# A change to a kernel

A Trainium2 kernel in Tile. Each change is traced through the code before it is run; then its result is given, and at the end why.

## The inputs

From the reference program:

~~~python
kernel_name = 'mk_adaln_ffn_d1_seqx_r2_178a76'
~~~

The reference program's inputs, by name, type and shape:

~~~text
x: float32 [2, 2048, 512]
cond_1024: float32 [2, 512]
L0_cond_weight: float32 [512, 512]
L0_ffn_gate_w: float32 [2, 512]
L0_ffn_w1: float32 [2, 512, 2048]
L0_ffn_b1: float32 [2, 2048]
L0_ffn_w2: float32 [2, 2048, 512]
L0_ffn_b2: float32 [2, 512]
L0_ffn_sw1: float32 [512, 2048]
L0_ffn_sb1: float32 [2048]
L0_ffn_sw2: float32 [2048, 512]
L0_ffn_sb2: float32 [512]
~~~

## The kernel

This version passes the check below. Parts that the changes do not touch are left out, as marked.

~~~python
import math
from contextlib import ExitStack
import concourse.bass as bass
import concourse.tile as tile
from concourse import mybir
from concourse.bass import ts
from concourse._compat import with_exitstack
F32 = mybir.dt.float32
I32 = mybir.dt.int32
AF = mybir.ActivationFunctionType
ALU = mybir.AluOpType
@with_exitstack
# ... lines 13 to 27 left out
):
    nc = tc.nc
    P = 128
    D, N = xT.shape
# ... lines 32 to 35 left out
    KD = D // P
    K2 = KD // 2
    T = 512
# ... lines 39 to 45 left out
    U = 2 * T
    NU = N // U
    NLARGE = NU - 1
    MID = NLARGE * U
# ... lines 50 to 59 left out
    box = {}
    const = ctx.enter_context(tc.tile_pool(name="const", bufs=1))
    wpool = ctx.enter_context(tc.tile_pool(name="wpool", bufs=3))
    work = ctx.enter_context(tc.tile_pool(name="work", bufs=1))
    dram = ctx.enter_context(tc.tile_pool(name="dram", bufs=1, space=bass.MemoryType.DRAM))
    psum = ctx.enter_context(tc.tile_pool(name="psum", bufs=4, space=bass.MemoryType.PSUM))
    def bank(tag, name):
        return psum.tile([P, T], F32, tag=tag, name=name)
    def io(name, shape=None):
        return work.tile(shape or [P, D], F32, tag="io", name=name, bufs=4)
    zs_all = work.tile([P, 7, K2, T], F32, tag="zs", name="zs_all")
    B11, T1, T2, T4, B21, B22, B12 = range(7)
    def zslot(i, W=T):
        return zs_all[:, i].rearrange("p k w -> p (k w)")[:, : K2 * W].rearrange("p (k w) -> p k w", k=K2)
    zD = dram.tile([N + P, D], F32, name="zD")
    zTD = [dram.tile([P, KD, U], F32, name=f"zTD{u}") for u in range(NU)]
# ... lines 76 to 80 left out
    LV = ("A11", "A12", "A22", "S1", "S2", "S3", "S4")
# ... lines 82 to 88 left out
    cw_sb = wpool.tile([P, KD, D], F32, tag="w2", name="cw_sb")
# ... lines 90 to 92 left out
    def load_xT(u, queue=nc.sync):
        xt[u] = work.tile([P, KD, U], F32, tag=f"h{u % 2}", name=f"xt{u}")
# ... lines 95 to 98 left out
    xt[0] = work.tile([P, KD, U], F32, tag="h0", name="xt0")
# ... lines 100 to 117 left out
    for _ in range(9):
# ... lines 119 to 125 left out
    before = const.tile([P, P], F32, name="before")
# ... lines 127 to 142 left out
    def sums(o, a11, a12, a21, a22):
# ... lines 144 to 152 left out
    cws = work.tile([P, B, KD, D], F32, tag="O", name="cws")
# ... lines 154 to 159 left out
    def sums0(b, tile):
        sums([tile[:, i] for i in range(4)], *halves(cws[:, b]))
        return tile
    modulate(0, (slice(0, half),))
    cwS = {0: wpool.tile([P, 4, K2, K2 * P], F32, tag="w2", name="cwS0")}
    cw2 = wpool.tile([P, KD, D], F32, tag="w2", name="cw2")
    dd = const.tile([P, KD, B], F32, name="dd")
    bsum = const.tile([P, KD], F32, name="bsum")
    def modulation_parts():
# ... lines 169 to 174 left out
        vr = work.tile([P, D], F32, tag="zrow", name="vr", bufs=2)
# ... lines 176 to 194 left out
    gdiff = work.tile([P, D], F32, tag="zrow", name="gdiff", bufs=2)
    def split_twice(todo):
        steps, held = [], {}
        def job(i, load, q, keep_sums, keep, keep_parts, then):
            def group(x, y):
                sums([y[:, : x(0, 0).shape[1], n] for n in range(4)],
# ... lines 201 to 203 left out
                    held[i] = wpool.tile([P, 4, D], F32, tag="w2", name="jobr")
                    load(held[i])
                return held[i]
            def first():
# ... lines 208 to 210 left out
                S = held["S"] = [
                    work.tile([P, 2, 2, D // 2], F32, tag="cs", name=f"jobs{l}", bufs=2) for l in range(2)
                ]
                a, b = slice(0, D // 2), slice(D // 2, D)
                sums([S[l // 2][:, l % 2] for l in range(4)],
# ... lines 216 to 219 left out
            def of_sums(l):
                S = held["S"][l]
                if l == 0:
                    y = work.tile([P, 2, 4, P], F32, tag="zp", name="y0")
                else:
                    y = work.tile([P, 2, 4, P], F32, tag="cr", name="y1", bufs=2)
                group(lambda k, m: S[:, :, k, ts(m, P)], y)
                keep(3 + 2 * l, 2, y)
            def of_blocks(l0):
                r = held[i]
                if l0 == 0:
                    y = work.tile([P, 2, 4, P], F32, tag="cr", name="yb", bufs=2)
                else:
                    y = work.tile([P, 1, 4, P], F32, tag="zrow", name="yc", bufs=2)
                rj = r.rearrange("p (j k) d -> p j k d", k=2)
                if l0 == 0:
                    part = lambda k, m, to=D // 2: rj[:, :, k, m * P : to]
                    n = 2
                else:
                    part = lambda k, m, to=D: rj[:, 1:2, k, D // 2 + m * P : to]
# ... lines 240 to 243 left out
            steps.append((4, first))
            steps.append((2.5, lambda: of_blocks(0)))
            steps.append((1.5, lambda: of_blocks(2)))
            if then:
                steps.append((4, lambda: then(q, held[i])))
            steps.append((2.5, lambda: of_sums(0)))
            steps.append((2.5, lambda: of_sums(1)))
        loads = []
        for i, j in enumerate(todo):
            job(i, *j)
        return loads[0], steps
    def job_w1(e, q):
# ... lines 256 to 263 left out
        def keep_parts(l0, n, x):
            to = w1E[e, q, :, l0 : l0 + n]
            nc.sync.dma_start(to[:, :, 0], x(0, 0)[:, :, :P])
            nc.sync.dma_start(to[:, :, 5:7].rearrange("p l m h -> p l (m h)"), x(1, 0))
# ... lines 268 to 279 left out
    def zeros_add(e, q, r):
        if q == 0:
            part[e] = work.tile([P, D], F32, tag="zrow", name=f"part{e}", bufs=2)
# ... lines 283 to 302 left out
    def split_hooks(n, wait):
        begin_first, steps = split_twice([split_jobs.pop(0) for _ in range(n)])
        total = sum(c for c, _ in steps)
        slots = 2 * (H2 - 1) - 2
        state = [0, 0.0]
        def step():
            for f in zero_late[:]:
                zero_late.remove(f)
# ... lines 311 to 315 left out
            while steps and state[1] + steps[0][0] / 2 <= upto:
                cost, f = steps.pop(0)
                state[1] += cost
                f()
        hooks = {c: [step] for c in range(H2 - 1)}
        hooks.update({("in", c): [step] for c in range(H2 - 1)})
        return hooks
# ... lines 323 to 325 left out
    def rows_of(u, j, tag="pa"):
        pt = bank(tag, f"pt{u}_{j}")
        for k in range(KD):
            nc.tensor.transpose(pt[:, ts(k, P)], zt[u][:, k, ts(j, P)], ident)
        zr = io(f"zr{u}_{j}")
        nc.scalar.copy(zr, pt)
        junk = work.tile([P, D], F32, tag="zp", name=f"junk{u}_{j}")
        c = u * (U // P) + j
        nc.vector.scalar_tensor_tensor(
            junk, zr, 1.0, gdiff, ALU.mult, ALU.mult, accum_out=score[:, c : c + 1],
        )
        nc.gpsimd.dma_start(zD[ts(c, P), :], zr)
    def z_sums(W=T, now=True):
        z = [zslot(i, W) for i in range(7)]
        steps = [
# ... lines 341 to 343 left out
        if now:
            for f in steps:
                f()
        return steps
    def quarter_sums(t, x):
        Q = x.shape[2] // 2
# ... lines 350 to 355 left out
        for slot, k, t in ((B11, 0, 0), (B21, K2, 0), (B22, K2, T), (B12, 0, T))[which]:
            nc.gpsimd.dma_start(zslot(slot), zTD[u][:, k : k + K2, t : t + T])
    lo, hi, t0, t1 = slice(0, K2), slice(K2, KD), slice(0, T), slice(T, U)
    def z_unit(u):
        b = u * U // (N // B)
        x_ = xt[u]
        z_ = zt[u] = work.tile([P, KD, U], F32, tag=f"h{2 + u % 2}", name=f"zt{u}")
# ... lines 363 to 366 left out
        x1, x2, x4 = (
            work.tile([P, K2, T], F32, tag=tag, name=f"x{i}_{u}", bufs=2)
            for i, tag in ((1, "cr"), (2, "cr"), (4, "cs"))
        )
        def product(tag, j, a, x, ps=None):
            start = ps is None
            if rows:
                rows_of(u - 1, rows.pop(0), "po" if j in (6, 7, 4, 3) else "pa")
# ... lines 375 to 383 left out
        def temps(tag):
            return [work.tile([P, T], F32, tag=tag, name=f"z{tag}{u}_{i}", bufs=2) for i in range(K2)]
# ... lines 386 to 388 left out
        p1 = product("po", 1, a11, x11)
        for i in range(K2):
            nc.scalar.copy(c1[i], p1[i])
# ... lines 392 to 394 left out
        if u == 0:
            modulate(0, (slice(half, D),))
            nc.vector.tensor_add(s1, a21, a22)
            sub_(x1, x12, x11)
            sub_(s2, s1, a11)
            sub_(s3, a11, a21)
            sub_(x2, x22, x1)
            sub_(x12, x22, x12)
            sub_(s4, a12, s2)
            sub_(x4, x21, x2)
        else:
            sub_(x1, x12, x11)
            sub_(x2, x22, x1)
            sub_(x12, x22, x12)
            sub_(x4, x21, x2)
        product("po", 2, a12, x21, p1)
        def rest1():
            for i in range(K2):
                scaled(z_[:, i, t0], p1[i], i)
        def rest5(p5):
            for i in range(K2):
                nc.vector.tensor_add(z_[:, K2 + i, t1], p5[i], u3[i])
                scaled(z_[:, K2 + i, t1], z_[:, K2 + i, t1], K2 + i)
        if u == 0:
            p5 = product("po", 5, s1, x1)
            next(modulation)
        p6 = product("pa", 6, s2, x2)
        for i in range(K2):
            nc.vector.tensor_add(u2[i], p6[i], c1[i])
# ... lines 424 to 426 left out
        p7 = product("pa", 7, s3, x12)
        for i in range(K2):
            nc.vector.tensor_add(u3[i], p7[i], u2[i])
        if u == 0:
            next(modulation)
        if u == NU - 1:
            z_sums()
            first[0][1]()
        if u > 0:
            p5 = product("po", 5, s1, x1)
        rest5(p5)
        if u == 0:
            modulate(1)
        if u == NU - 1:
            first[1][1]()
        if u == 1:
            cwS[1] = sums0(1, wpool.tile([P, 4, K2, K2 * P], F32, tag="w2", name="cwS1"))
        p4 = product("pa", 4, a22, x4)
        for i in range(K2):
            nc.vector.tensor_add(z_[:, K2 + i, t0], p4[i], u3[i])
            scaled(z_[:, K2 + i, t0], z_[:, K2 + i, t0], K2 + i)
        nc.gpsimd.dma_start(zTD[u][:, :, t0], z_[:, :, t0])
        product("po", 3, s4, x22, p5)
        for i in range(K2):
            nc.vector.tensor_add(z_[:, i, t1], p5[i], u2[i])
            scaled(z_[:, i, t1], z_[:, i, t1], i)
        nc.gpsimd.dma_start(zTD[u][:, :, t1], z_[:, :, t1])
        for j in rows:
            rows_of(u - 1, j)
# ... lines 456 to 462 left out
    def pair_blocks(wa, wb):
        at = {
            "A11": (wa, 0), "S1": (wa, 2), "S2": (wa, 4), "S3": (wa, 6),
            "A12": (wb, 0), "A22": (wb, 2), "S4": (wb, 4),
        }
        return {l: w[:, i : i + K2] for l, (w, i) in at.items()}
    def made_of(a1, keep=None):
        def made(c):
            wa, wb = pair_tiles(f"m_{c}")
            a21 = work.tile([P, K2, P], F32, tag="hs", name=f"a21_{c}", bufs=2)
# ... lines 473 to 477 left out
            def make():
                sums([w[l] for l in LV[3:]], w["A11"], w["A12"], a21, w["A22"])
                if keep is not None:
                    to = keep(c)
                    nc.gpsimd.dma_start(to[:, 2:8], wa[:, 2:8])
                    nc.gpsimd.dma_start(to[:, 12:14], wb[:, 4:6])
# ... lines 484 to 487 left out
    for c in range(H2):
        for at, k, half_ in ((0, 0, 0), (8, K2, 0), (10, K2, H2)):
            copies.append((s1W[c, :, at : at + 2], shared_a1(c + half_)[:, k : k + K2, :]))
# ... lines 491 to 497 left out
    first = []
    for u in range(NU):
        if u == NU - 1:
            first += [made(c) for c in range(2)]
        z_unit(u)
        if u + 2 < NU:
# ... lines 504 to 515 left out
    def sort_parts():
# ... lines 517 to 566 left out
        box["tab"] = tab_i
        yield
        def step(acc, r, at, by, name):
            jump = small(name, [P, NB])
            nc.vector.tensor_scalar(jump, r, at, by, ALU.is_ge, ALU.mult)
            nc.vector.tensor_add(acc, acc, jump)
        def line(name, of, by, plus):
            v = small(name)
            nc.vector.tensor_scalar(v, of, by, plus, ALU.mult, add)
# ... lines 576 to 581 left out
        by = line("by0", ua, -1.0, float(MID + T))
        nc.vector.tensor_sub(by, by, tb)
        step(pos0, r0, ua, by, "j0")
        at = small("at1")
        nc.vector.tensor_add(at, ua, tb)
        step(pos0, r0, at, line("by1", pc2, -1.0, 2.0 * P), "j1")
# ... lines 588 to 590 left out
        at = line("at2", ua, -1.0, float(MID))
        step(pos, r1, at, tb, "j2")
        at3 = line("at3", at, 1.0, float(T))
# ... lines 594 to 624 left out
        box["idx"] = idx
# ... lines 626 to 632 left out
    def run_late(n, ahead=2):
        begin_late(n)
        for _ in range(min(n, len(late))):
            late.pop(0)[0]()
        begin_late(ahead)
    def unit(name, W, src, bias, row, hooks, after):
        V = 2 * W
        def half_bank(tag, name):
            return bank(tag, name)[:, :W]
        weights, a2, d2, first_ws, split, split1 = src
        h11, h22, h12 = (
            work.tile([P, H2, W], F32, tag=f"h{i}", name=f"h{i}{name}") for i in (0, 1, 3)
        )
        h21 = None
        def end_before(part):
            nonlocal h21
            for f in box.get("tail", ((), ()))[part]:
# ... lines 650 to 652 left out
            h21 = work.tile([P, H2, W], F32, tag="h2", name=f"h2{name}")
        Q = W // 2
        def quarter(x):
            return x.rearrange("p k w -> p (k w)").rearrange("p (c q) -> p c q", q=Q)
        places = [quarter(zslot(i, W)) for i in range(7)]
        class Operand:
            def __init__(self, x, at):
                left, right = slice(0, Q), slice(Q, W)
                b11, b12, b21, b22 = x[:, :H4, left], x[:, :H4, right], x[:, H4:, left], x[:, H4:, right]
                t1, t2, t4 = (places[i] for i in at[:3])
                t3 = places[at[3]] if len(at) > 3 else b12
                self.of = {"a11": b11, "S1": t1, "S2": t2, "S3": t3, "a22": t4, "a12": b21, "S4": b22}
                self.sums = [
                    lambda: nc.vector.tensor_sub(t1, b12, b11),
                    lambda: nc.vector.tensor_sub(t2, b22, t1),
                    lambda: nc.vector.tensor_sub(t3, b22, b12),
                    lambda: nc.vector.tensor_sub(t4, b21, t2),
                ]
        if split is not None:
            x1 = Operand(h11, (0, 1, 3, 2))
        def layer1_once():
            ws = list(first_ws) + [weights(c) for c in range(len(first_ws), 2)]
            class Pair:
                def __init__(self, c):
                    self.c, self.w = c, ws[c][0]
                    self.s1, self.u2, self.u3 = (
                        work.tile([P, W], F32, tag=tag, name=f"{tag}{name}_{c}", bufs=2)
                        for tag in ("s1", "u2", "u3")
                    )
                    self.b1 = half_bank("pa", f"p1{name}_{c}")
                def product(self, ps, l, zi, start=False):
                    for k in range(K2):
                        nc.tensor.matmul(
                            ps, self.w[l][:, k, :], zslot(zi, W)[:, k, :],
# ... lines 687 to 691 left out
                def p1(self):
                    self.product(self.b1, "A11", B11, True)
# ... lines 694 to 696 left out
                def p2(self):
                    self.product(self.b1, "A12", B21)
                    self.relu(h11[:, self.c, :], self.b1, 0)
                def p5(self):
                    self.b5 = half_bank("po", f"p5{name}_{self.c}")
                    self.product(self.b5, "S1", T1, True)
                def p6(self):
                    self.product(self.b1, "S2", T2)
                    nc.scalar.copy(self.u2, self.b1)
                def p7(self):
                    self.product(self.b1, "S3", B12)
                    nc.scalar.copy(self.u3, self.b1)
                def c22(self):
                    nc.vector.tensor_add(h22[:, self.c, :], self.b5, self.u3)
                def p4(self):
                    self.product(self.b1, "A22", T4)
                    self.relu(h21[:, self.c, :], self.b1, 1)
                def end(self):
                    self.relu(h12[:, self.c, :], h12[:, self.c, :], 0)
                    self.relu(h22[:, self.c, :], h22[:, self.c, :], 1)
                def p3(self):
                    self.product(self.b5, "S4", B22)
                    nc.vector.tensor_add(h12[:, self.c, :], self.b5, self.u2)
            before, ended = None, []
            for c in range(H2):
                if c == 0:
                    ws[0][1]()
                if c + 1 < H2:
                    ws[c + 1][1]()
                pair = Pair(c)
                pair.p1()
                if c == 0:
                    end_before(0)
                if c < H2 - 1:
                    pair.p5()
# ... lines 732 to 737 stand in the diff
                    before.p2()
                    for f in hooks.get(("in", c), ()):
                        f()
                    pair.p6()
                    before.p3()
                    pair.p7()
                    pair.p5()
                    pair.c22()
                else:
                    pair.p6()
                    if c == 0:
                        end_before(1)
                    for f in hooks.get(("in", c), ()):
                        f()
                    if before:
                        before.p3()
                        before.p2()
                    pair.p7()
                    pair.c22()
                if len(ws) < min(c + 3, H2):
# ... lines 758 to 760 left out
                if c > 1:
                    ended.pop(0)()
                for f in hooks.get(c, ()):
                    f()
                ended.append(pair.end)
                before = pair
            before.p4()
            if split is not None:
                for f in x1.sums:
                    f()
            before.p3()
            for f in ended:
                f()
        def layer1_twice():
            def plan(j):
                return [
                    ("A11", B11, h11, None), ("S2", T2, h12, h11), ("S3", B12, h21, h12), ("S1", T1, h22, None),
                    ("A12", B21, h11, h11), ("A22", T4, h21, h21), ("S4", B22, h12, h12),
                ][j]
            steps = [(j, g) for j in range(7) for g in range(2)]
            ws = list(first_ws)
            wb_later = []
            def load(n):
                j, g = steps[n]
# ... lines 785 to 794 left out
            class Operand1:
                def __init__(self, j, t=None):
                    x = zslot(plan(j)[1], W)
                    b11, b12, b21, b22 = x[:, 0, :Q], x[:, 0, Q:], x[:, 1, :Q], x[:, 1, Q:]
                    if t is None:
                        t = work.tile([P, 4, Q], F32, tag="cr", name=f"t{name}_{j}", bufs=2)
                        quarter_sums(t, x)
                    t1, t2, t3, t4 = (t[:, i] for i in range(4))
                    self.of = {"a11": b11, "S1": t1, "S2": t2, "S3": t3, "a22": t4, "a12": b21, "S4": b22}
            plus = nc.vector.tensor_add
            adds, relus, later = [], [], []
            class Step:
                def __init__(self, n, x):
                    self.n, self.x = n, x
                    j, self.g = self.j, _ = steps[n]
                    self.w = ws[n]
                    self.o = quarters(plan(j)[2], self.g)
                    self.base = None if plan(j)[3] is None else quarters(plan(j)[3], self.g)
                    self.s1, self.u2, self.u3 = (
                        work.tile([P, W], F32, tag=tag, name=f"{tag}{name}_{n}", bufs=2)
# ... lines 815 to 817 left out
                def product(self, ps, m, start=False):
                    k = PARTS.index(m)
                    w = self.w[k // 4]
                    for i in range(2):
                        nc.tensor.matmul(
                            halves_of(ps)[:, i], w[:, i, k % 4], self.x.of[m],
# ... lines 824 to 830 left out
                        plus(self.o[i], halves_of(b), halves_of(u))
                def p1(self):
                    self.product(self.b1, "a11", True)
                    nc.scalar.copy(self.s1, self.b1)
                def p2(self):
                    self.product(self.b1, "a12")
                    if self.base:
                        plus(self.o[0], halves_of(self.b1), self.base[0])
                    else:
                        nc.scalar.copy(self.o[0], halves_of(self.b1))
                def p5(self):
                    self.b5 = bank("po", f"S1{name}_{self.n}")
                    self.product(self.b5, "S1", True)
                def p6(self):
                    self.product(self.b1, "S2")
                    nc.scalar.copy(self.u2, self.b1)
                def p7(self):
                    self.product(self.b1, "S3")
                    nc.scalar.copy(self.u3, self.b1)
                    self.out2(3, self.b5, self.u3)
                def p4(self):
                    self.product(self.b1, "a22")
                    if self.base:
                        t = work.tile([P, W], F32, tag="cs", name=f"c{name}_{self.n}", bufs=2)
                        nc.scalar.copy(t, self.b1)
                        plus(self.o[2], halves_of(t), self.base[2])
                    else:
                        nc.scalar.copy(self.o[2], halves_of(self.b1))
                    nc.scalar.copy(self.b1, self.s1)
                def p3(self):
                    self.product(self.b5, "S4")
                    self.out2(1, self.b5, self.u2)
                def end(self):
                    g = self.g
                    relus.extend(later)
                    later.clear()
                    done = {3: (h22, 1), 4: (h11, 0), 5: (h21, 1), 6: (h12, 0)}.get(self.j)
                    if self.j == 3:
                        for o, x in ((h12, h22), (h22, h21)):
                            for m in range(2):
                                at = slice(m * H4 + 2 * g, m * H4 + 2 * g + 2)
                                adds.append(lambda o=o[:, at], x=x[:, at]: plus(o, o, x))
                    if done:
                        now = [] if self.j == 4 else later
                        h, half = done
                        for c in (2 * g, 2 * g + 1, H4 + 2 * g, H4 + 2 * g + 1):
                            now.append(lambda c=c: nc.scalar.activation(
                                h[:, c, :], h[:, c, :], AF.Relu,
                                bias=bias[:, c + half * H2 : c + half * H2 + 1], scale=1.0,
                            ))
                        if self.j == 4:
                            relus[:0] = now
            beside = [hooks.get(k, ()) for c in range(H2) for k in (("in", c), c)]
            state = [0, 0]
            def more():
                state[0] += 1
                upto = min(len(beside), len(beside) * state[0] // (2 * len(steps) - 2))
# ... lines 888 to 891 left out
            def give(todo, n):
                for _ in range(min(n, len(todo))):
                    todo.pop(0)()
            first_sums = z_sums(W, False)
            x = Operand1(0, box.pop("t"))
            before = None
            for n, (j, g) in enumerate(steps):
                if 2 < n + 2 < len(steps):
                    load(n + 2)
                step = Step(n, x)
                step.p1()
                if n == 0:
                    end_before(0)
                step.p5()
                if before:
                    before.p4()
                step.p6()
                if n == 0:
                    end_before(1)
                give(relus, 2)
                give(adds, 2)
                more()
                if n == 0:
                    give(first_sums, 2)
                if n == len(steps) - 1:
                    before.p3()
                    step.p7()
                    before.p2()
                else:
                    if before:
                        before.p3()
                        before.p2()
                    step.p7()
                give(wb_later, 1)
                give(relus, 2 if n < len(steps) - 1 else 0)
                give(adds, 2)
                if n == 0:
                    give(first_sums, 2)
                else:
                    run_late(1)
                if g == 1:
                    x = x_next
                elif j < 6:
                    x_next = Operand1(j + 1)
                if before:
                    before.end()
                if n >= len(steps) - 3:
# ... lines 939 to 950 stand in the diff
            layer1_once()
        run_late(len(late))
        o_t = work.tile([P, KD, V], F32, tag="O", name=f"o{name}")
        lo, hi, t0, t1 = slice(0, K2), slice(K2, KD), slice(0, W), slice(W, V)
        o11, o12, o21, o22 = o_t[:, lo, t0], o_t[:, lo, t1], o_t[:, hi, t0], o_t[:, hi, t1]
        def at(name):
            for f in hooks.get(name, ()):
                f()
        left, right = slice(0, D // 2), slice(D // 2, D)
        def layer2_once():
            def product(tag, j, wsrc, h, ps=None):
                w = wpool.tile([P, H2, D // 2], F32, tag="w2", name=f"w2{name}_{j}")
                for k, part in enumerate(wsrc):
                    n = H2 // len(wsrc)
                    nc.sync.dma_start(w[:, k * n : (k + 1) * n], part)
                start = ps is None
                if start:
                    ps = [half_bank(tag, f"q{j}{name}_{i}") for i in range(K2)]
                for c in range(H2):
                    for i in range(K2):
# ... lines 971 to 975 left out
            def block_sums(o, x0, x1):
                for c in range(0, H2, 2):
                    nc.vector.tensor_sub(o[:, c : c + 2, :], x0[:, c : c + 2, :], x1[:, c : c + 2, :])
# ... lines 979 to 987 left out
            at("m0")
            block_sums(h11, h12, h11)
            q3 = product("pa", 3, d2(3), h22)
            for i in range(K2):
                nc.scalar.copy(o12[:, i], q3[i])
            product("po", 2, [a2(1)[:, :, left]], h21, q1)
            for i in range(K2):
                nc.scalar.activation(o11[:, i], q1[i], AF.Identity, bias=row[:, i : i + 1], scale=1.0)
            block_sums(h12, h22, h12)
            at("m1")
            block_sums(h22, h22, h11)
            q7 = product("pa", 7, d2(2), h12)
            block_sums(h21, h21, h22)
            q6 = product("po", 6, d2(1), h22)
            at("m2")
            tt(o21, q6, o22)
            nc.vector.tensor_add(o12, o12, o21)
            tt(o21, q7, o21)
            q5 = product("po", 5, d2(0), h11)
            at("m3")
            stt(o22, q5, row[:, K2:], o21)
            stt(o12, q5, row[:, :K2], o12)
            q4 = product("pa", 4, [a2(1)[:, :, right]], h21)
            at("m4")
            stt(o21, q4, row[:, K2:], o21)
        def parts(l):
            if l[0] == "S":
                k0, k1 = d2(int(l[1]) - 1)
            else:
                blocks = a2(int(l[2]) - 1)[:, :, right if l == "A22" else left]
                k0, k1 = blocks[:, :H4, :], blocks[:, H4:, :]
            return k0[:, :, :P], k1, split(LV.index(l))
        def layer2_twice():
            c1, c2 = (work.tile([P, K2, W], F32, tag="cr", name=f"c{i}{name}", bufs=2) for i in range(2))
            places.append(quarter(c1))
            def difference(o, x0, x1):
                return [
                    lambda c=c: nc.vector.tensor_sub(o[:, c : c + 2, :], x0[:, c : c + 2, :], x1[:, c : c + 2, :])
                    for c in range(0, H2, 2)
                ]
            x3, x2 = Operand(h22, (4, 5, 6, 7)), Operand(h21, (0, 1, 2, 3))
            x5, x7 = Operand(h11, (4, 5, 6, 7)), Operand(h12, (1, 2, 3))
            x6, x4 = Operand(h22, (4, 5, 6)), Operand(h21, (1, 2, 3))
            def plus(o, x, b=None):
                if b is None:
                    return [lambda: nc.vector.tensor_add(o, o, x)]
                return [
                    lambda i=i: nc.vector.scalar_tensor_tensor(
                        o[:, i], o[:, i], b[:, i : i + 1], x[:, i], add, add
                    )
                    for i in range(K2)
                ]
            def seven_weights(step, l):
                a11, both, sums_of = parts(l)
                w = {}
                t = wpool.tile([P, H4, 4, P], F32, tag="w2", name=f"w2{name}_{step}_0")
                nc.sync.dma_start(t[:, :, 0], a11)
                nc.sync.dma_start(t[:, :, 1:], sums_of[:, :, :3])
                w.update({m: t[:, :, i] for i, m in enumerate(("a11", "S1", "S2", "S3"))})
                t = wpool.tile([P, 3 * H4 * P], F32, tag="w2", name=f"w2{name}_{step}_1")
                u = t[:, : 2 * H4 * P].rearrange("p (c d) -> p c d", d=2 * P)
                nc.sync.dma_start(u, both)
                w["a12"], w["a22"] = u[:, :, :P], u[:, :, P:]
                w["S4"] = t[:, 2 * H4 * P :].rearrange("p (c d) -> p c d", d=P)
                nc.sync.dma_start(w["S4"], sums_of[:, :, 3])
                return w
            class Seven:
                def __init__(self, step, l, x, o):
                    self.step, self.x = step, x
                    self.w = asked.pop(step)
                    self.o11, self.o12, self.o21, self.o22 = (
# ... lines 1059 to 1061 left out
                    self.s1, self.u2 = (
                        work.tile([P, Q], F32, tag=tag, name=f"{tag}{name}_{step}", bufs=2) for tag in ("s1", "u2")
                    )
                    self.u3 = work.tile([P, Q], F32, tag="u3q", name=f"u3{name}_{step}")
                    self.b1 = bank("pa", f"a11{name}_{step}")[:, :Q]
                def product(self, ps, m, start=False):
                    for c in range(H4):
                        nc.tensor.matmul(
                            ps, self.w[m][:, c, :], self.x.of[m][:, c, :],
# ... lines 1071 to 1080 left out
                def p1(self):
                    self.product(self.b1, "a11", True)
                    nc.scalar.copy(self.s1, self.b1)
                def p5(self):
                    self.b5 = bank("po", f"S1{name}_{self.step}")[:, :Q]
                    self.product(self.b5, "S1", True)
                def p6(self):
                    self.next_sum("S2", self.u2, self.s1)
                def p7(self):
                    self.next_sum("S3", self.u3, self.u2)
                def c22(self):
                    nc.vector.tensor_add(self.o22, self.b5, self.u3)
                def p4(self):
                    self.next_sum("a22", self.o21, self.u3)
                    if self.chain:
                        nc.scalar.copy(self.b1, self.s1)
                def p3(self):
                    self.product(self.b5, "S4")
                    nc.vector.tensor_add(self.o12, self.b5, self.u2)
                def p2(self):
                    self.product(self.b1, "a12")
                    nc.scalar.copy(self.o11, self.b1)
            before, asked = None, {1: seven_weights(1, "A11")}
            following = {1: (3, "S4"), 3: (2, "A12"), 2: (5, "S1"), 5: (7, "S3"), 7: (6, "S2"), 6: (4, "A22")}
# ... lines 1105 to 1111 stand in the diff
                else:
# ... lines 1113 to 1122 stand in the diff
                    done = max(done, upto)
                    if n == 4 and step in following:
                        asked[following[step][0]] = seven_weights(*following[step])
                    at(("n", step, n))
                before = this
            at("m0")
            rlo, rhi = row[:, :K2], row[:, K2:]
            seven(1, "A11", x1, o21, x3.sums)
            seven(3, "S4", x3, o12, x2.sums + difference(h11, h12, h11))
            seven(2, "A12", x2, o11, x5.sums + difference(h12, h22, h12), 2)
            seven(5, "S1", x5, o22, difference(h22, h22, h11) + x7.sums)
            at("m2")
            seven(7, "S3", x7, c1, difference(h21, h21, h22) + x6.sums)
            seven(6, "S2", x6, c2, x4.sums + plus(o12, o22) + plus(o11, o21, rlo) + plus(o22, c1))
            at("m3")
            seven(4, "A22", x4, c2, plus(o21, c2) + plus(o12, o21, rlo)
                  + plus(o22, o21, rhi) + plus(o21, c1), 5)
            at("m4")
            box["tail"] = [before.p3], [before.p2, *plus(o21, c2, rhi)]
        if split is None:
            layer2_once()
        else:
            layer2_twice()
        def put(j):
            then = after(j)
            def rest():
                pt = bank("pa", f"po{name}_{j}")
                for k in range(KD):
                    nc.tensor.transpose(pt[:, ts(k, P)], o_t[:, k, ts(j, P)], ident)
                then(pt)
            return rest
# ... lines 1154 to 1156 left out
    def piece(name, zt, n, load, bias, hooks, after):
# ... lines 1158 to 1168 left out
        for g in range(NG):
            wa, wb = load(g)
            h = work.tile([P, GC, T], F32, tag=f"h{g % 2}", name=f"h{name}_{g}")
# ... lines 1172 to 1184 left out
            if prev is not None:
                layer2(*prev)
            prev = (wb, h, g)
            for f in hooks.get(g, ()):
                f()
        late.append(lambda: lambda: layer2(*prev, [after(j) for j in range(n // P)]))
    def hosted(name, zt, load, bias, after):
        W = 2 * P
        po = []
        ws = [load(0, W)]
        def step(c):
            w = ws[c]
            if c + 1 < H2:
                ws.append(load(c + 1, W))
            if c == 0:
                po.append(bank("po", f"po{name}"))
            h = work.tile([P, 2, P], F32, tag="hs", name=f"h{name}_{c}", bufs=2)
            ph = bank("pa", f"ph{name}_{c}")
            for i in range(2):
                for k in range(KD):
                    nc.tensor.matmul(
                        ph[:, ts(i, P)], w[:, k * W + i * P : k * W + (i + 1) * P], zt[:, k, :],
# ... lines 1207 to 1213 left out
            def second():
                for i in range(2):
                    at = KD * W + i * D
                    nc.tensor.matmul(
                        po[0], h[:, i, :], w[:, at : at + D],
# ... lines 1219 to 1222 left out
            box[name] = second
        hooks = {("in", c): [lambda c=c: step(c)] for c in range(H2)}
        hooks.update({c: [lambda: box.pop(name)()] for c in range(H2)})
        return hooks
# ... lines 1227 to 1256 left out
    def begin(k):
        ev = nc.values_load(
            box["tab"][:, k : k + 1], engines=(mybir.EngineType.SP,), min_val=0, max_val=E - 1,
            skip_runtime_bounds_check_because="a comparison's result, 0 or 1",
        )
        b1p = work.tile([P, HC], F32, tag="b1p", name=f"b1p{k}", bufs=3)
        nc.sync.dma_start(b1p, b1T[bass.ds(ev, 1), :, :].rearrange("e p c -> p (e c)"))
        if pieces[k][1] >= T:
            zero = work.tile([P, KD], F32, tag="zc", name=f"zc{k}", bufs=2)
            nc.sync.dma_start(zero, zeroR[bass.ds(ev, 1), :].rearrange("e (k p) -> p (e k)", p=P))
        else:
            zero = work.tile([P, D], F32, tag="zrow", name=f"zrow{k}", bufs=2)
            nc.sync.dma_start(zero, zeroR[bass.ds(ev, 1), :].to_broadcast([P, D]))
        return ev, b1p, zero
    def gather(r, c):
        nc.gpsimd.indirect_dma_start(
            out=r, out_offset=None, in_=zD[:, :],
            in_offset=bass.IndirectOffsetOnAxis(ap=box["idx"][:, c : c + 1], axis=0),
        )
    def turn(name, rows, to, which=None):
        for q in range(KD) if which is None else which:
# ... lines 1278 to 1280 left out
            nc.scalar.copy(to(q), pt[:, : len(rows) * P])
    def prepare_unit(k):
        s0, n = pieces[k]
        W = n // 2
        slots = {(0, 0): B11, (1, 0): B21, (1, 1): B22, (0, 1): B12}
        def m0():
            rows = []
            for i in range(2):
                t = work.tile([P, 2, D], F32, tag="cs", name=f"rows{k}_{i}", bufs=2)
                rows += [t[:, 0], t[:, 1]]
            rows += [work.tile([P, D], F32, tag="u3", name=f"row{k}_{i}", bufs=2) for i in range(2)]
# ... lines 1292 to 1295 left out
            box["rows"] = rows
        def half(t, which):
            rows = box["rows"][t * (W // P) : (t + 1) * (W // P)]
            turn(f"{k}_{t}", rows, lambda q: zslot(slots[q // K2, t], W)[:, q % K2, :], which)
        def first_sums():
            if n < U:
                box["z"] = z_sums(W, False)
                box["z"].pop(0)()
            else:
                box["t"] = work.tile([P, 4, W // 2], F32, tag="cs", name=f"t{k}", bufs=2)
                quarter_sums(box["t"], zslot(B11, W))
        return {
            "m0": [m0, lambda: box.update(b=begin(k))],
# ... lines 1309 to 1313 left out
            ("n", 4, 8): [lambda: [f() for f in box.pop("z", ())]],
        }
    def prepare_rows(k, key, tile_of, at0, at1):
        s0, n = pieces[k]
        def first():
# ... lines 1319 to 1322 left out
            box[key] = zt, rows, begin(k)
        def second():
            zt, rows, _ = box[key]
            per = T // n
            for q0 in range(0, KD, per):
                pt = bank("pa", f"pst{k}_{q0}")
                for q in range(q0, q0 + per):
                    for j, r in enumerate(rows):
                        at = (q - q0) * n + j * P
                        nc.tensor.transpose(pt[:, at : at + P], r[:, ts(q, P)], ident)
                nc.scalar.copy(zt[:, q0 : q0 + per, :n], pt.rearrange("p (q n) -> p q n", n=n))
        return {at0: [first], at1: [second]}
    def zp_tile():
        return work.tile([P, KD, 2 * P], F32, tag="zp", name="zp")
# ... lines 1337 to 1342 left out
    def routed_after(k, zero=None):
        def after(j):
            c = pieces[k][0] // P + j
            at = bass.IndirectOffsetOnAxis(ap=box["idx"][:, c : c + 1], axis=0)
            ar = io(f"ar{c}")
            nc.gpsimd.indirect_dma_start(out=ar, out_offset=None, in_=accD[:, :], in_offset=at)
            if zero is not None:
                nc.vector.tensor_add(ar, ar, zero)
            def then(pt):
                nc.vector.tensor_add(ar, pt, ar)
                nc.gpsimd.indirect_dma_start(out=out[:, :], out_offset=at, in_=ar, in_offset=None)
            return then
        return after
    LARGE, HALF, SMALLS = NLARGE, NLARGE + 1, NLARGE + 2
# ... lines 1357 to 1371 left out
    def first_weights(get, which=((0,), (1,), (2,)), make=False):
        def do():
            weights = get()
            box["ws"] = []
            for c in which:
# ... lines 1377 to 1379 left out
                box["ws"].append(w[:2])
        def first_make():
            w, make = box["ws"][0]
            make()
            box["ws"][0] = w, lambda: None
        return {("n", 6, 5): [do], ("n", 4, 4): [first_make]} if make else {("n", 6, 5): [do]}
    def next_routed(k):
        which = [(LV.index(l), g) for l, g in (("A11", 0), ("A11", 1), ("S2", 0))]
        return merge(prepare_unit(k), first_weights(
            lambda: routed_weights(k, box["b"][0]), which if k < NLARGE else ((0,), (1,)), k == NLARGE
        ))
    def next_small(k, at0=("n", 3, 1), at1=("n", 4, 8)):
        return prepare_rows(k, "zp", zp_tile, at0, at1)
    box["ws"] = [(w, lambda: None) for w, _ in first]
    for u in range(NU):
        hooks = split_hooks(5, 2 if u == 0 else 1)
        if u == 0:
            hooks = merge(hooks, {c: [sort_step] for c in [*range(1, H2 - 1), "m2"]})
        elif u < 3:
            hooks = merge(hooks, {k: [sort_step] for c in range(H2) for k in (("in", c), c)})
        if u == 2:
# ... lines 1401 to 1408 stand in the diff
            hooks = merge(hooks, {
                ("n", 6, 7): [lambda: load_z(u + 1, slice(0, 3))],
                ("n", 4, 2): [lambda: load_z(u + 1, slice(3, 4))],
                ("n", 4, 7): [lambda: box.update(z=z_sums(now=False)), lambda: box["z"].pop(0)()],
                ("n", 4, 8): [lambda: box["z"].pop(0)()] * 3,
            })
        if u < 2:
            todo = (copies[: 3 * H2], copies[3 * H2 :])[u]
            n = 5 if u == 0 else 3
            for i, step in enumerate((1, 3, 2, 5, 7, 6)):
                hooks = merge(hooks, {("n", step, 4): [
                    lambda to=to, of=of: nc.sync.dma_start(to, of) for to, of in todo[i * n : (i + 1) * n]
                ]})
        if u + 1 < NU:
            hooks = merge(hooks, first_weights(lambda: shared_weights(u + 1)))
        else:
            hooks = merge(hooks, next_routed(0), next_small(SMALLS))
        unit(f"s{u}", T, shared_src(u, box["ws"]), b1_sb[:, E, :], bsum, hooks, shared_after(u))
    def hosted_small(k):
        zp, _, (ev, b1s, zrow) = box["zp"]
        own = one_of(ev)
        def load(c, W):
            w = wpool.tile([P, KD * W + 2 * D], F32, tag="w2", name=f"ws{k}_{c}")
            nc.sync.dma_start(
                w[:, : KD * W].rearrange("p (k h) -> p k h", k=KD),
                w1[own, :, ts(c, W)].rearrange("e (k p) h -> p (e k) h", p=P),
            )
            nc.sync.dma_start(
                w[:, KD * W :].rearrange("p (c d) -> p c d", c=2),
                w2[own, ts(c, W), :].rearrange("e (c p) d -> p (e c) d", p=P),
            )
            return w
        return hosted(f"r{k}", zp[:, :, :P], load, b1s, routed_after(k, zrow))
    for k in range(NLARGE + 1):
        ev, b1p, zcol = box["b"]
        one = one_of(ev)
        src = (
# ... lines 1446 to 1450 left out
            box["ws"],
# ... lines 1452 to 1454 left out
        if k < NLARGE:
            hooks = merge(hosted_small(SMALLS + k), next_routed(k + 1))
        else:
            hooks = next_small(HALF, "m1", "m3")
        if k + 1 < NLARGE:
            hooks = merge(hooks, next_small(SMALLS + k + 1))
        unit(f"r{k}", pieces[k][1] // 2, src, b1p, zcol, hooks, routed_after(k))
    s0, n = pieces[HALF]
    zt, _, (ev, b1p, zrow) = box["zp"]
    one = one_of(ev)
    def load(g):
        at = 2 * (g % 3)
        a = zs_all[:, at : at + 2].rearrange("p s k w -> p (s k w)").rearrange("p (k h) -> p k h", k=KD)
        nc.sync.dma_start(a, w1[one, :, ts(g, GC * P)].rearrange("e (k p) h -> p (e k) h", p=P))
        c = wpool.tile([P, GC, D], F32, tag="w2", name=f"w2l_{g}")
        nc.sync.dma_start(c, w2[one, ts(g, GC * P), :].rearrange("e (c p) d -> p (e c) d", p=P))
        return a, c
    piece("l", zt, n, load, b1p, {}, routed_after(HALF, zrow))
    run_late(len(late))
def kernel(x, cond_1024, L0_cond_weight, L0_ffn_gate_w, L0_ffn_w1, L0_ffn_b1,
# ... lines 1475 to 1479 left out
    B, S, D = a["x"].shape
    P = 128
    KD = D // P
# ... lines 1483 to 1512 left out
~~~

## The check

Each version is built for the chip and then run in the instruction-level simulator with its race detector on. The run must end, and the outputs must be finite and agree with the reference within bounds. A version can fail by a data race, a semaphore race, a deadlock, NaN or inf, wrong values, a read of memory that it has not written, or a refusal by the build. The simulator fills memory that was never written with NaN and refuses most reads of bytes that still belong to an earlier tile. Tile gives a tile its slot at its first write; tiles of one tag take their slots in the order in which the code first writes them, while other ready work may be reordered; a deadlock over slots is found when the kernel is built.

## Change 1, to the kernel above

~~~diff
--- before.py
+++ after.py
@@ -732,6 +732,8 @@
                 if before:
                     before.p4()
                     before.p1_again()
+                for f in hooks.get(("at", c), ()):
+                    f()
                 if c == H2 - 1:
                     pair.p2()
                     pair.p1_again()
@@ -939,12 +941,15 @@
                     give(x1.sums, {1: 2}.get(len(steps) - n, 1))
                 more()
                 before = step
-            before.p4()
-            before.p3()
-            before.p2()
-            give(x1.sums, 1)
-            before.end()
-            give(relus + later, 16)
+            def ended():
+                todo = relus + later
+                relus.clear()
+                later.clear()
+                return todo
+            def end_last():
+                before.end()
+                return ended()
+            box["first layer"] = before, ended(), end_last
         if split1:
             layer1_twice()
         else:
@@ -1105,7 +1110,11 @@
             def seven(step, l, x, o, fill, from_=1):
                 nonlocal before
                 this = Seven(step, l, x, o)
-                if before is None:
+                relus = []
+                if before is None and "first layer" in box:
+                    last, relus, end_last = box.pop("first layer")
+                    order = [this.p1, last.p4, this.p5, last.p3, this.p6, last.p2, this.p7]
+                elif before is None:
                     order = [this.p1, this.p5, this.p6, this.p7]
                 elif step == 4:
                     order = [this.p1, before.p4, this.p6, before.p3, before.p2, this.p7, this.p5, this.p4]
@@ -1113,10 +1122,19 @@
                     order = [this.p1, before.p4, before.p3, before.p2, this.p6, this.p5, this.p7]
                 fill, done = list(fill), 0
                 slots = min(7, len(order)) - from_ + 1
+                both = [this.p5, this.p7]
                 for n, f in enumerate(order, 1):
                     f()
-                    if n == (7 if before else 4):
-                        this.c22()
+                    if f in both:
+                        both.remove(f)
+                        if not both:
+                            this.c22()
+                    if relus is not None and before is None and n > 1:
+                        if len(order) == 7 and n == 6:
+                            relus += end_last()
+                        for g in relus[:4]:
+                            g()
+                        del relus[:4]
                     upto = -(-len(fill) * max(0, n - from_ + 1) // slots)
                     for g in fill[done:upto]:
                         g()
@@ -1401,8 +1419,9 @@
             hooks = merge(hooks, {"m2": [sort_step]})
         if u == 0:
             hooks = merge(hooks, {
-                ("in", 0): [lambda: [rows_of(NU - 1, j) for j in range(3)]],
-                0: [lambda: [rows_of(NU - 1, j) for j in range(3, 6)]],
+                ("at", 0): [lambda: [rows_of(NU - 1, j) for j in range(2)]],
+                ("in", 0): [lambda: [rows_of(NU - 1, j) for j in range(2, 4)]],
+                0: [lambda: [rows_of(NU - 1, j) for j in range(4, 6)]],
                 ("in", 1): [lambda: [rows_of(NU - 1, j) for j in range(6, U // P)]],
             })
         if u < NU - 1:
~~~

### Trace

1. Hunks in order.
 - Hunk 1, `layer1_once`: runs a new hook list `("at", c)` between `before.p1_again()` and the `c == H2 - 1` branch.
 - Hunk 2, end of `layer1_twice`: the last Step's `p4`, `p3`, `p2`, one `give(x1.sums, 1)`, `end` and the leftover relus are no longer issued there. A tuple goes into `box["first layer"]`. Touched: the last Step's `b1`/`b5` banks, `s1`/`u2`, its operand in `zs_all`, `h12`.
 - Hunk 3, `seven`: the first call pops that tuple and gets the order `[this.p1, last.p4, this.p5, last.p3, this.p6, last.p2, this.p7]`.
 - Hunk 4, `seven` loop: `c22` is issued once both `p5` and `p7` are out, and relus are handed out four per trip.
 - Hunk 5, `u == 0` hooks: `rows_of` batches become 2, 2, 2 and the rest, the first under `("at", 0)`.

2. Hunks 1 and 5: are all rows still produced? The sets are `range(2)`, `range(2, 4)`, `range(4, 6)`, `range(6, U // P)`, which equals the old union 0 to 7 with U = 1024. Only `layer1_once` serves `("at", c)`; `layer1_twice` lists only `("in", c)` and `c` in `beside`. Shared unit 0 starts with `box["ws"] = [(w, lambda: None) for w, _ in first]`, two entries of (weights, make), which is what `ws[0][1]()` in `layer1_once` consumes. At c = 0 `before` is None, and each row takes one "pa" bank and one "io" tile that rotate. Nothing is lost here.

3. Hunk 4, is `c22` still at the right place? `f in both` compares bound methods, equal for the same object and function. With the four-entry order, `p5` is n = 2 and `p7` n = 4, so `c22` comes at 4 as before. For step 4, `p7` is 6 and `p5` 7, so 7. For the other orders `p7` is last at 7. For the new order `p5` is 3 and `p7` is 7. `c22` reads `b5` and `u3`, both written by then.

4. Hunk 2, is a sum of `x1` lost with `give(x1.sums, 1)`? The last three trips give `{1: 2}.get(len(steps) - n, 1)`: 14 steps, so n = 11 gives 1, n = 12 gives 1, n = 13 gives 2. That is 4, the length of `x1.sums`. The removed call had nothing left to pop.

5. Are the relus complete? `ended()` copies and clears `relus + later`. At n = 6, after `last.p2`, `end_last()` runs `before.end()` (j = 6, so four `h12` relus go to `later`) and returns them. Six trips of four can drain 24, more than the old flush of 16. The deferred `h12` relus come after `last.p2` writes its quarter. The first reader of `h12` in a fill is `difference(h11, h12, h11)` in `seven(3, ...)`, later in code order. This closes.

6. PSUM and small tiles: `last.b1` and `this.b1` are "pa", `last.b5` and `this.b5` "po", with four buffers each, so both pairs can live together. `s1` and `u2` have two buffers, one for `last` and one for `this`. `u3q` is separate from `u3`. No slot cycle follows from these. The "w2" tiles stay undecided.

7. What do the deferred products read? The last step is n = 13, j = 6, g = 1. `plan(6)` is `("S4", B22, h12, h12)`. Its operand is `Operand1(6)`, with `x = zslot(plan(j)[1], W)`, so `zslot(B22)`. From `B11, T1, T2, T4, B21, B22, B12 = range(7)`, B22 is slot 5. There `b21 = x[:, 1, :Q]` and `b22 = x[:, 1, Q:]` are direct views of slot 5, under "a12" and "S4". Only S1, S2, S3 and a22 live in the separate "cr" tile `t`. So `last.p4` reads `t`, but `last.p3` ("S4") and `last.p2` ("a12") read slot 5 itself.

8. Question: does something write slot 5 before those products? The call is `seven(1, "A11", x1, o21, x3.sums)`, with `x3 = Operand(h22, (4, 5, 6, 7))`. In `Operand`, `t1, t2, t4 = (places[i] for i in at[:3])`, so t1 = `places[4]`, t2 = `places[5]`, t4 = `places[6]`, and t3 = `places[7]`, a view of `c1`. `places[i]` is `quarter(zslot(i, W))`, a full view of the same slot: K2·W = 1024 elements as four rows of Q = 256 for W = 512. So `places[5]` covers exactly `zslot(B22)`. The second entry of `sums` is `nc.vector.tensor_sub(t2, b22, t1)`, writing all of it.

9. Running the fill loop: `from_` = 1, `slots = min(7, 7) - 1 + 1` = 7, `len(fill)` = 4, `upto` = ceil(4n/7).
 - n = 1, `this.p1`: upto 1, t1 into slot 4. Slot 4 (B21) belonged to j = 4, already finished.
 - n = 2, `last.p4`: upto 2, t2 into slot 5.
 - n = 3, `this.p5`: upto 2, nothing.
 - n = 4, `last.p3`: its matmuls read `b22` in slot 5; then upto 3, t3 into `c1`.
 - n = 5: upto 3.
 - n = 6, `last.p2`: its matmuls read `b21` in slot 5; then upto 4, t4 into slot 6.
 The write of slot 5 is issued before both reads.

10. Could this be a race instead, or be reordered to the old value? Both accesses are to the same `zs_all` bytes and Tile tracks the read after the write, so `last.p3` waits for the subtraction. The order is code order and fixed: the matmuls get a layer-2 sum of `h22` in place of the transposed z block. Those bytes are written and finite, so neither NaN nor a stale tile results. In the old code all three products were issued before `layer2_twice` began, so slot 5 was free by then.

11. Is the path taken? `next_routed` fetches three weight groups for `k < NLARGE`, matching `layer1_twice`, and `prepare_unit` makes `box["t"]` when n = U. `layer1_twice` uses `x1`, which exists only where `split is not None`, so `layer2_twice` follows and pops the tuple. At least one large routed unit is affected.

12. How far does it spread? `p3` feeds `out2(1, b5, u2)`. `p2` adds the wrong a12 product into `o[0]`, both in the g = 1 part of `h12`. After the relu, `h12` enters `x7` and the differences, hence the routed expert's output for the unit's tokens. Operands of a wrong kind give errors of the signal's own size.

13. Weighing: hooks, `c22`, the relus, the four `x1` sums and the PSUM banks hold. The certain fault is the overwrite of `zslot(B22)` by the second `x3` sum, on every schedule. The forecast is finite outputs that disagree with the reference.

Verdict before the run: it gives wrong values (chance of passing: 4 in 100).

### Result

The version deadlocked.

~~~text
DeadlockException: Deadlock detected!
Tile w2r0_3_1_5740 (needed by I-5741, InstDMACopy from kernel.py::1054) is waiting for a slot of tag 'w2' of pool 'wpool' (bufs=3); all of that tag's slots are held by w2r0_1_0_5657, w2r0_1_1_5660, w2r0_3_0_5737.
Tile cr0_13_5712 (needed by I-5713, InstTensorCopy from kernel.py::857) is waiting for a slot of tag 'cs' of pool 'work' (bufs=2); all of that tag's slots are held by rows1_0_5663, rows1_1_5664.
Tile ar1_6179 (needed by I-6182, InstDMACopy from kernel.py::1366) is waiting for a slot of tag 'io' of pool 'work' (bufs=4); all of that tag's slots are held by ar0_6175, zr1_0_5667, zr1_1_5668, zr6_0_5776.
If the tiles on a line above must be live at the same time, raise bufs= for their tag or give some of them another tag.
  line 1527, in kernel: with tile.TileContext(nc) as tc:
~~~

## Trying a fix

The second line decides: `cr0_13` is not of tag "cr". It is `c{name}_{self.n}` in `p4` of Step 13, tag "cs", bufs=2. Hunk 2 moved that `p4` into the first `seven`, behind `at("m0")`. There `m0` of `prepare_unit(1)` has filled both "cs" slots with `rows1_0` and `rows1_1`. Their release needs transposes and `nc.scalar.copy` calls that are likely issued much later, behind this copy and products depending on it. `w2r0_3_1` needs step 1's p7; `ar1` waits likewise. The last `p4` must do without a "cs" tile: adding straight from `self.b1`, as `p2` does, claims no slot and leaves the gathers early. Trace steps 7 to 9 also hold: `x3` overwrites `places[5]` too early. Swapping its second and third places puts that write at n = 6, after `last.p2`.

~~~diff
--- before.py
+++ after.py
@@ -854,6 +854,8 @@
                     self.product(self.b1, "a22")
                     if self.base:
-                        t = work.tile([P, W], F32, tag="cs", name=f"c{name}_{self.n}", bufs=2)
-                        nc.scalar.copy(t, self.b1)
+                        t = self.b1
+                        if self.n < len(steps) - 1:
+                            t = work.tile([P, W], F32, tag="cs", name=f"c{name}_{self.n}", bufs=2)
+                            nc.scalar.copy(t, self.b1)
                         plus(self.o[2], halves_of(t), self.base[2])
                     else:
@@ -1031,5 +1033,5 @@
                     for c in range(0, H2, 2)
                 ]
-            x3, x2 = Operand(h22, (4, 5, 6, 7)), Operand(h21, (0, 1, 2, 3))
+            x3, x2 = Operand(h22, (4, 6, 5, 7)), Operand(h21, (0, 1, 2, 3))
             x5, x7 = Operand(h11, (4, 5, 6, 7)), Operand(h12, (1, 2, 3))
             x6, x4 = Operand(h22, (4, 5, 6)), Operand(h21, (1, 2, 3))
~~~

The last `p4` claims no "cs" slot, and its addition reads `b1` before `s1` is copied back. `x3` writes slot 4, slot 6, `c1`, then slot 5 at n = 6, after both reads. `x5` refills the three slots only after step 3's `p4`, so the swap is safe there. The risk is another slot cycle behind the first, most likely over the deferred Step's weight tile, whose loading lines are left out. Chance of passing: 80 in 100.

The patched version passed the check.

The pass confirms that both edits together build and agree with the reference; the patched version was not run on a chip. The patch cures the fault for the check. It gives up the SBUF copy in the last `p4` alone, so VectorE reads `b1` from PSUM and the copy back of `s1` waits for that addition. The swap in `x3` was not run alone, so only the code argues for it. That the transposes come much later was a guess at left-out hook keys.

## Why change 1 failed

The deciding rule is in the check's text: tiles of one tag are first written in code order. A tile that the code writes after the holders of all its slots cannot go ahead of them, and the deadlock shows that here their release waits for that tile. That it waits through layer 2 is inferred, because the hook keys of the transposes are left out. Before change 1, `before.p4()` stood inside `layer1_twice`, ahead of `m0`. The overwrite of `zslot(B22)` follows another rule: Tile orders a read after the write that the code puts first.

On a chip. The build stops while the instructions are being ordered, so no program exists and nothing reaches a chip.

The trace in hindsight. Step 6 is where the trace failed. It lists "pa", "po", `s1`, `u2` and `u3q`, concludes "No slot cycle follows from these." and leaves "w2" undecided. It never lists the "cs" tile allocated inside the moved `p4`, and step 1 omits it as well. Setting that tile beside the two that `m0` writes first would have shown three tiles for `bufs=2`.

Steps 7 to 10 found a second fault that the printed code supports, and the fill counts of step 9 recount correctly. Its wrong values were never seen, because the build stopped first. The patched version removes it with `(4, 6, 5, 7)`: slot 5 is written at n = 6, after `last.p2`.

Step 13 called that fault certain on every schedule and forecast finite outputs, although the "cs" slots had not been checked and no schedule could be built.

To carry over. When a change defers a function past a hook, list every tile allocated inside that function and compare its tag and `bufs` with the tiles the hook now writes first. Then check whether those holders can be released without the deferred result.
